# A change to a kernel

A Trainium2 kernel in Tile for eight cores. Each change is traced through the code before it is run; then its result is given, and at the end why.

## The inputs

From the reference program:

~~~python
kernel_name = 'mk_conv_preact_d1_conv_nchw256_d2cb5a'
_drawn_inputs = setup_float32
def setup_float32(seed: int = 0):
    np.random.seed(seed)
    _w = jnp.asarray
    def _rec_inputs():
        import jax
        import jax.numpy as jnp
        _gk = jax.random.key(0)
        x = -0.0003957 + 1 * jax.random.normal(jax.random.fold_in(_gk, 1), (16, 256, 56, 56), jnp.float32)
        return x
    x = _rec_inputs()
    def _L0_conv_setup():
        import jax, jax.numpy as jnp
        import numpy as np
        DIM, K, B, H, W = (256, 7, 16, 56, 56)
        EPS = 1e-05
        def _conv(x, w, pad, groups=1):
            return jax.lax.conv_general_dilated(x, w, window_strides=(1, 1), padding=[(pad, pad), (pad, pad)], dimension_numbers=('NCHW', 'OIHW', 'NCHW'), feature_group_count=groups)
        def _bn(x, g, b, m, v):
            scale = g / jnp.sqrt(v + EPS)
            bias = b - m * scale
            return x * scale[None, :, None, None] + bias[None, :, None, None]
        def _silu(x):
            return x * jax.nn.sigmoid(x)
        key = jax.random.key(0)
        ks = jax.random.split(key, 12)
        f = lambda k_, shp, s=0.05: jax.random.normal(k_, shp, jnp.float32) * s
        d = {'x': jax.random.normal(ks[0], (B, DIM, H, W), jnp.float32), 'w3': f(ks[1], (DIM, DIM, 3, 3)), 'g1': 1.0 + f(ks[2], (DIM,)), 'b1': f(ks[3], (DIM,)), 'm1': f(ks[4], (DIM,)), 'v1': jax.random.uniform(ks[4], (DIM,), jnp.float32) + 0.5, 'w1': f(ks[5], (DIM, DIM, 1, 1)), 'g2': 1.0 + f(ks[6], (DIM,)), 'b2': f(ks[7], (DIM,)), 'm2': f(ks[8], (DIM,)), 'v2': jax.random.uniform(ks[8], (DIM,), jnp.float32) + 0.5, 'dw7': f(ks[9], (DIM, 1, 7, 7)), 'dwk': f(ks[10], (DIM, 1, K, K)), 'g3': 1.0 + f(ks[11], (DIM,)), 'b3': f(ks[11], (DIM,)), 'm3': f(ks[11], (DIM,)), 'v3': jax.random.uniform(ks[11], (DIM,), jnp.float32) + 0.5}
        return d
    _L0_conv_all = _L0_conv_setup()
    _L0_conv_in = {k: v for k, v in _L0_conv_all.items() if k in ('w3', 'g1', 'b1', 'm1', 'v1', 'w1', 'g2', 'b2', 'm2', 'v2', 'dw7', 'dwk', 'g3', 'b3', 'm3', 'v3', )}
    del _L0_conv_all
    return {
        "x": x,
        "L0_conv_w3": _L0_conv_in["w3"],
        "L0_conv_g1": _L0_conv_in["g1"],
        "L0_conv_b1": _L0_conv_in["b1"],
        "L0_conv_m1": _L0_conv_in["m1"],
        "L0_conv_v1": _L0_conv_in["v1"],
        "L0_conv_w1": _L0_conv_in["w1"],
        "L0_conv_g2": _L0_conv_in["g2"],
        "L0_conv_b2": _L0_conv_in["b2"],
        "L0_conv_m2": _L0_conv_in["m2"],
        "L0_conv_v2": _L0_conv_in["v2"],
        "L0_conv_dw7": _L0_conv_in["dw7"],
        "L0_conv_dwk": _L0_conv_in["dwk"],
        "L0_conv_g3": _L0_conv_in["g3"],
        "L0_conv_b3": _L0_conv_in["b3"],
        "L0_conv_m3": _L0_conv_in["m3"],
        "L0_conv_v3": _L0_conv_in["v3"],
    }
def setup_float32(seed=0):
    import zlib
    import numpy as np
    out = dict(_drawn_inputs(seed))
    spreads = {}
    factors = {'L0_conv_b1': 3.752,
     'L0_conv_m1': 3.216,
     'L0_conv_g2': 3.666,
     'L0_conv_b2': 3.26,
     'L0_conv_m2': 3.269,
     'L0_conv_b3': 3.17,
     'L0_conv_m3': 3.018}
    for name, (base, spread) in spreads.items():
        noise = np.random.default_rng([zlib.crc32(name.encode()), seed]).standard_normal(out[name].shape)
        drawn = base * np.exp(spread * noise) if base else spread * noise
        out[name] = jnp.asarray(drawn.astype(out[name].dtype))
    for name, factor in factors.items():
        out[name] = (out[name] * factor).astype(out[name].dtype)
    return out
def setup_inputs():
    return {k: jnp.asarray(v).astype(jnp.bfloat16) for k, v in setup_float32(0).items()}
~~~

## The kernel

This version passes the check below.

~~~python
import concourse.tile as tile
from concourse import mybir, bass
from concourse.libnrt import PhysicalAddress
from concourse.masks import make_identity
from concourse.replica_groups import get_dma_mask_from_physical, logical_to_physical_core_id
BF = mybir.dt.bfloat16
F32 = mybir.dt.float32
HF = mybir.dt.float16
ET = mybir.EngineType
AF = mybir.ActivationFunctionType
ALU = mybir.AluOpType
HW = 3136
W = 56
PW = 62
NB = 7
BW = NB * W
CHUNKS = [[(0, 2), (2, 2), (4, 2), (6, 1)]] * 2 + [[(0, 1), (1, 2), (3, 2), (5, 2)], [(k, 1) for k in range(7)]]
WARM = 20
HALVES = [(0, 0), (0, 1), (1, 0), (2, 1), (2, 2)]
PAR = ["g1", "b1", "m1", "v1", "g2", "b2", "m2", "v2", "g3", "b3", "m3", "v3"]
GI = [[3, -2, -2, 1, 1, 0], [0, -2, 2, 2, -2, 0], [0, -2, -2, 4, 4, 12]]
def input_shard_spec():
    return {"x": (("core_a", "core_b", "hbm"), None, None, None)}
def arm_route(arm):
    rank = arm.logical % 8
    lead = (arm.logical - rank) % 128
    pd = logical_to_physical_core_id(lead, arm.node_id_4, trn_type="TRN2")
    mask = get_dma_mask_from_physical(arm.pa.phys, pd)
    while bin(mask).count("1") > 8:
        mask &= mask - 1
    return rank, PhysicalAddress.from_phys(pd), mask
def kernel(tc, ins, outs):
    nc = tc.nc
    out = outs[0]
    x = ins["x"]
    p_ = {k[len("L0_conv_"):]: v for k, v in ins.items() if k.startswith("L0_conv_")}
    outv = out.rearrange("n c h w -> n c (h w)")
    xv = x.rearrange("n (b p) h w -> p n b (h w)", p=128)
    units = [(i, b) for i in range(2) for b in range(2)]
    NC, NU = 4, 4
    parts = {(u, c): 2 if (u, c) in HALVES else 1 for u, cs in enumerate(CHUNKS) for c in range(len(cs))}
    width = {k: CHUNKS[k[0]][k[1]][1] * 8 * W // parts[k] for k in parts}
    gat = {(*k, h): nc.dram_tensor(f"gat{k[0]}{k[1]}{h}", [8, 128, width[k]], BF, kind="Internal")
           for k in parts for h in range(parts[k])}
    Z = nc.dram_tensor("ztab", [256, 147], BF, kind="Internal")
    with tc.sbuf_pool(name="const", bufs=1) as cp, \
            tc.sbuf_pool(name="stacks", bufs=2) as sp, \
            tc.sbuf_pool(name="small", bufs=4) as wp, \
            tc.sbuf_pool(name="evp", bufs=8) as ep, \
            tc.sbuf_pool(name="late1", bufs=1) as lp1, \
            tc.sbuf_pool(name="late", bufs=2) as lp, \
            tc.sbuf_pool(name="reps", bufs=2) as rp, \
            tc.psum_pool(name="psd", bufs=2) as psd, \
            tc.psum_pool(name="psw", bufs=2) as psw:
        xt = {u: cp.tile([128, HW], BF, name=f"xt{u[0]}{u[1]}") for u in units}
        xn = cp.tile([128, 14, NB, PW], BF, name="xn")
        Vb = [cp.tile([128, 6, 58, 14], HF, name=f"V{b}") for b in range(3)]
        V = {(0, 0): Vb[0], (0, 1): Vb[1], (1, 0): Vb[2], (1, 1): Vb[0]}
        wU = cp.tile([128, 2, 2, 3, 6, 128], HF, name="wU")
        wD = cp.tile([112, 32, 8, 56], BF, name="wD")
        dpl = [cp.tile([128, 6, 28, 14], HF, name=f"dpl{h}") for h in range(2)]
        d4 = cp.tile([128, 3, 392], HF, name="d4")
        tt = cp.tile([128, 6, 392], HF, name="tt")
        par = cp.tile([128, 12, 2], BF, name="par")
        Dn = cp.tile([128, 8, BW], BF, name="Dn")
        setup = tc.sbuf_pool(name="setup", bufs=1)
        su = setup.__enter__()
        idn = su.tile([128, 3, 6, 128], HF, name="idn")
        first = tc.sbuf_pool(name="first", bufs=1)
        su0 = first.__enter__()
        kn = su0.tile([128, 2, 2, 49], BF, name="kn")
        kz = su0.tile([128, 2, 147], BF, name="kz")
        ident = su0.tile([128, 128], BF, name="ident")
        w3r = [p.tile([128, 2304], BF, name=f"w3r{m}") for m, p in enumerate((su0, su))]
        w1r = [p.tile([128, 256], BF, name=f"w1r{m}") for m, p in enumerate((su0, su))]
        half = HW // 2
        def load_params(eng, qs, ns=range(3)):
            for n in ns:
                for q in qs:
                    eng.dma_start(out=par[:, 4 * n + q, :], in_=p_[PAR[4 * n + q]].rearrange("(b p) -> p b", p=128))
        order = tc.manual_schedule(engines={ET.SP, ET.PE, ET.DVE, ET.Activation, ET.Pool})
        order.__enter__()
        nc.scalar.dma_start(out=xt[0, 0][:, 0:half], in_=xv[:, 0, 0, 0:half])
        nc.scalar.dma_start(out=xt[0, 0][:, half:HW], in_=xv[:, 0, 0, half:HW])
        load_params(nc.sync, (3, 0), range(2))
        for n, k in enumerate(("dw7", "dwk")):
            nc.sync.dma_start(out=kn[:, n], in_=p_[k].rearrange("(b p) o kh kw -> p b (o kh kw)", p=128))
        nc.sync.dma_start(out=w3r[0][:], in_=p_["w3"][0:128].rearrange("o i kh kw -> o (i kh kw)"))
        nc.sync.dma_start(out=w1r[0][:], in_=p_["w1"][0:128].rearrange("o i kh kw -> o (i kh kw)"))
        make_identity(nc, ident[:])
        load_params(nc.gpsimd, (3, 0), [2])
        G = cp.tile([128, 128], F32, name="G")
        nc.gpsimd.memset(G[:], 0.125)
        g3d = G[:].rearrange("p (a c) -> p a c", c=8)
        nc.gpsimd.affine_select(out=g3d, in_=g3d, compare_op=ALU.is_ge, fill=0.0, base=0,
                                pattern=[[-8, 16], [0, 8]], channel_multiplier=1)
        nc.gpsimd.affine_select(out=g3d, in_=g3d, compare_op=ALU.is_ge, fill=0.0, base=7,
                                pattern=[[8, 16], [0, 8]], channel_multiplier=-1)
        mh = cp.tile([128, 8], F32, name="mh")
        nc.gpsimd.memset(mh[:], -0.5)
        nc.gpsimd.memset(xn[:, :, :, 0:3], 0.0)
        nc.gpsimd.memset(xn[:, :, :, 59:62], 0.0)
        nc.gpsimd.memset(xn[:, 0:3, 0, :], 0.0)
        nc.gpsimd.memset(xn[:, 11:14, 6, :], 0.0)
        nc.vector.memset(tt[:, 0:2], 0.0)
        nc.vector.memset(kz[:], 0.0)
        nc.vector.memset(wD[:, 0:16].bitcast(F32), 0.0)
        wz = tt[:, 0:2].rearrange("p k f -> p (k f)")
        wps = psd.tile([128, 3, 512], F32, name="psd")
        for _ in range(WARM):
            nc.tensor.matmul(wps[:, 0], lhsT=wz[:, 0:128], rhs=wz[:, 128:640], start=True, stop=True)
        warm = wp.tile([128, 1], F32, name="warm")
        nc.scalar.activation(out=warm[:], in_=ident[:, 0:1], func=AF.Silu)
        for kw_ in range(3):
            for v in range(6):
                nc.scalar.mul(out=idn[:, kw_, v, :], in_=ident[:], mul=float(GI[kw_][v]))
        def late_setup():
            for h in range(2):
                nc.gpsimd.memset(dpl[h][:, 0, :, 0:1], 0.0)
                nc.gpsimd.memset(dpl[h][:, 5, :, 13:14], 0.0)
            for b in range(2):
                v_edges(b)
        def v_edges(b):
            nc.gpsimd.memset(Vb[b][:, :, 0:1, :], 0.0)
            nc.gpsimd.memset(Vb[b][:, :, 57:58, :], 0.0)
        def later_setup():
            nc.gpsimd.memset(wD[:, 16:32].bitcast(F32), 0.0)
        def stats_a(i, b, between=None, lo=0, hi=7, st=None):
            if st is None:
                st = wp.tile([128, 7, 6], F32, name="st")
            for c in range(lo, hi):
                nc.vector.bn_stats(out=st[:, c, :], in_=xt[i, b][:, c * 448:(c + 1) * 448])
                if between:
                    between.get(c, lambda: None)()
            if hi < 7:
                return st
            mv = wp.tile([128, 2], F32, name="mv")
            nc.vector.bn_aggr(out=mv[:], in_=st[:])
            nc.vector.scalar_tensor_tensor(out=mv[:, 1:2], in0=mv[:, 0:1], scalar=mv[:, 0:1], in1=mv[:, 1:2],
                                           op0=ALU.mult, op1=ALU.add)
            return mv
        def stats_b(mv, fill=None, fill2=None, wide=False, pool=False):
            ps = (psd.tile([128, 3, 512], F32, name="psd")[:, 0] if wide else psw.tile([128, BW], F32, name="psw"))[:, 0:2]
            nc.tensor.matmul(ps, lhsT=G[:], rhs=mv[:], start=True, stop=True)
            if fill:
                fill()
            gm = wp.tile([128, 2], F32, name="gm")
            nc.vector.tensor_copy(out=gm[:], in_=ps)
            vg = wp.tile([128, 1], F32, name="vg")
            nc.vector.tensor_mul(out=vg[:], in0=gm[:, 0:1], in1=gm[:, 0:1])
            nc.vector.tensor_scalar(out=vg[:], in0=vg[:], scalar1=gm[:, 1:2], scalar2=-1.0, op0=ALU.subtract, op1=ALU.mult)
            nc.vector.tensor_scalar(out=vg[:], in0=vg[:], scalar1=0.0, scalar2=1e-5, op0=ALU.max, op1=ALU.add)
            rstd = wp.tile([128, 1], F32, name="rstd")
            nc.gpsimd.tensor_tensor(out=rstd[:], in0=vg[:], in1=mh[:, 0:1], op=ALU.pow)
            if fill2:
                fill2()
            nb = wp.tile([128, 1], F32, name="nb")
            eng = nc.gpsimd if pool else nc.vector
            eng.tensor_scalar(out=nb[:], in0=gm[:, 0:1], scalar1=rstd[:], scalar2=-1.0, op0=ALU.mult, op1=ALU.mult)
            return rstd[:], nb[:]
        def normalise(i, b, eng=nc.gpsimd):
            rstd, nb = nrm[i, b]
            x3 = xt[i, b][:].rearrange("p (k r w) -> p r k w", k=NB, r=8)
            for o_, i_ in ((xn[:, 3:11, :, 3:59], x3),
                           (xn[:, 0:3, 1:7, 3:59], x3[:, 5:8, 0:6, :]),
                           (xn[:, 11:14, 0:6, 3:59], x3[:, 0:3, 1:7, :])):
                eng.tensor_scalar(out=o_, in0=i_, scalar1=rstd, scalar2=nb, op0=ALU.mult, op1=ALU.add)
        def stack(i, b, half=None):
            if half != 1:
                stk[i, b] = sp.tile([112, 16, NB, PW], BF, name="stk")
            t = stk[i, b]
            for g in range(16) if half is None else range(8 * half, 8 * half + 8):
                nc.sync.dma_start(out=t[:, g].rearrange("p k w -> p (k w)"),
                                  in_=xn[8 * g:8 * g + 8].rearrange("p r k w -> p (r k w)"))
        def dw_table():
            nc.vector.tensor_add(out=kz[:, :, 49:98], in0=kn[:, 0], in1=kn[:, 1])
            nc.sync.dma_start(out=Z[:, :].rearrange("(b p) f -> p b f", p=128), in_=kz[:])
        def dw_weights(b):
            z = Z[:, :]
            for c in range(8):
                src = bass.AP(z.tensor, (128 * b + c) * 147, [[7, 14], [8 * 147, 16], [1, 56]])
                nc.sync.dma_start(out=wD[14 * c:14 * c + 14, 16 * b:16 * b + 16, c, :], in_=src)
        ve = cp.tile([128, 3, 2], F32, name="ve")
        rs = cp.tile([128, 3, 2], F32, name="rs")
        sc = cp.tile([128, 3, 2], F32, name="sc")
        bi = cp.tile([128, 3, 2], F32, name="bi")
        b12 = cp.tile([128, 2], F32, name="b12")
        p4 = par[:].rearrange("p (n q) b -> p n q b", q=4)
        def bn_a(lo, hi):
            nc.vector.tensor_scalar(out=ve[:, lo:hi], in0=p4[:, lo:hi, 3, :], scalar1=1e-5, scalar2=None, op0=ALU.add)
            nc.gpsimd.tensor_tensor(out=rs[:, lo:hi], in0=ve[:, lo:hi],
                                    in1=mh[:, 2 * lo:2 * hi].rearrange("p (a b) -> p a b", b=2), op=ALU.pow)
        def bn_s(lo, hi):
            nc.vector.tensor_mul(out=sc[:, lo:hi], in0=rs[:, lo:hi], in1=p4[:, lo:hi, 0, :])
        def bn_b():
            bn_s(2, 3)
            nc.vector.tensor_mul(out=bi[:], in0=sc[:], in1=p4[:, :, 2, :])
            nc.vector.tensor_sub(out=bi[:], in0=p4[:, :, 1, :], in1=bi[:])
            nc.vector.tensor_add(out=b12[:], in0=bi[:, 0, :], in1=bi[:, 1, :])
        t1 = [p.tile([128, 256], F32, name=f"t1{m}") for m, p in enumerate((su0, su))]
        def dense_scale(m):
            hv = w3r[m][:].bitcast(HF)
            if m == 0:
                for kb in range(2):
                    half_ = slice(1152 * kb, 1152 * kb + 1152)
                    nc.scalar.mul(out=hv[:, half_], in_=w3r[m][:, half_], mul=sc[:, 0, m:m + 1])
                nc.scalar.mul(out=t1[m][:], in_=w1r[m][:], mul=sc[:, 1, m:m + 1])
            else:
                nc.vector.tensor_scalar(out=hv, in0=w3r[m][:], scalar1=sc[:, 0, m:m + 1], scalar2=None, op0=ALU.mult)
                nc.vector.tensor_scalar(out=t1[m][:], in0=w1r[m][:], scalar1=sc[:, 1, m:m + 1], scalar2=None, op0=ALU.mult)
        def dense_join(m):
            c3 = w3r[m][:].bitcast(HF).rearrange("p (i t) -> p i t", t=9)[:, :, 4]
            nc.vector.tensor_add(out=c3, in0=c3, in1=t1[m][:])
        def dense_weights(m, n):
            kb, kh = divmod(n, 3)
            s3 = w3r[m][:].bitcast(HF).rearrange("p (i t) -> p i t", t=9)
            ps = psd.tile([128, 3, 512], F32, name="psd")
            for kw_ in range(3):
                lt = s3[:, kb * 128:(kb + 1) * 128, kh * 3 + kw_]
                for h in range(2):
                    lo = 1 if (h == 0 and kw_ > 0) else 0
                    hi = 2 if (h == 1 and kw_ == 1) else 3
                    nc.tensor.matmul(ps[:, h, lo * 128:hi * 128], lhsT=lt, rhs=idn[:, kw_, h * 3 + lo:h * 3 + hi, :],
                                     start=kw_ == 0, stop=kw_ == 2)
            nc.scalar.mul(out=wU[:, m, kb, kh, :, :].rearrange("p (h v) o -> p h (v o)", h=2), in_=ps[:, 0:2, 0:384], mul=1.0 / 12.0)
        def planes(i, b, h, slot, parts=range(3), pool=True):
            rstd, nb = nrm[i, b]
            d = dpl[slot]
            x4 = xt[i, b][:, h * half:(h + 1) * half].rearrange("p (h t q) -> p h t q", h=28, q=4)
            io = [(d[:, 1:5].rearrange("p k h t -> p k (h t)"), x4.rearrange("p h t q -> p q (h t)")),
                  (d[:, 0, :, 1:14], x4[:, :, 0:13, 3]),
                  (d[:, 5, :, 0:13], x4[:, :, 1:14, 0])]
            for k in parts:
                if pool:
                    nc.gpsimd.tensor_scalar(out=io[k][0], in0=io[k][1], scalar1=rstd, scalar2=nb, op0=ALU.mult, op1=ALU.add)
                else:
                    nc.scalar.activation(out=io[k][0], in_=io[k][1], func=AF.Identity, bias=nb, scale=rstd)
        def transform(i, b, h, slot, part=None):
            D = dpl[slot][:].rearrange("p k h t -> p k (h t)")
            o = V[i, b][:, :, 1 + 28 * h:29 + 28 * h, :].rearrange("p v h t -> p v (h t)")
            sub, add, ts = nc.vector.tensor_sub, nc.vector.tensor_add, nc.vector.tensor_scalar
            if part == 1:
                return transform_out(o)
            ts(out=d4[:], in0=D[:, 0:3], scalar1=4.0, scalar2=None, op0=ALU.mult)
            sub(out=tt[:, 0:2], in0=D[:, 3:5], in1=d4[:, 1:3])
            sub(out=tt[:, 2:4], in0=D[:, 3:5], in1=D[:, 1:3])
            sub(out=tt[:, 4], in0=d4[:, 0], in1=d4[:, 2])
            ts(out=tt[:, 2], in0=tt[:, 2], scalar1=2.0, scalar2=None, op0=ALU.mult)
            sub(out=tt[:, 5], in0=D[:, 5], in1=D[:, 3])
            if part is None:
                transform_out(o)
        def transform_out(o):
            sub, add = nc.vector.tensor_sub, nc.vector.tensor_add
            add(out=o[:, 1:4:2], in0=tt[:, 1:4:2], in1=tt[:, 0:3:2])
            sub(out=o[:, 2:5:2], in0=tt[:, 1:4:2], in1=tt[:, 0:3:2])
            add(out=o[:, 0], in0=tt[:, 4], in1=tt[:, 3])
            nc.vector.scalar_tensor_tensor(out=o[:, 5], in0=tt[:, 2], scalar=-2.0, in1=tt[:, 5], op0=ALU.mult, op1=ALU.add)
        def dw_step(b, stk, j):
            ps = psw.tile([128, BW], F32, name="psw")
            for d in range(7):
                for h in range(2):
                    g = 2 * j + h
                    lt = wD[:, 16 * b + g].rearrange("p c (o k) -> p k (c o)", k=7)[:, d]
                    nc.tensor.matmul(ps[64 * h:64 * h + 64, :], lhsT=lt, rhs=stk[:, g, :, d:d + W],
                                     start=d == 0, stop=d == 6, tile_position=(0, 64 * h))
            ev = ep.tile([128, BW], BF, name="ev")
            nc.scalar.copy(out=ev[:], in_=ps[:])
            return lambda: nc.sync.dma_start(out=Dn[16 * j:16 * j + 16].rearrange("p o f -> p (o f)"), in_=ev[:])
        nrm, stk = {}, {}
        ch = {}
        mv = stats_a(0, 0, {1: dw_table, 2: lambda: bn_a(0, 2), 4: lambda: bn_s(0, 2)})
        load_params(nc.gpsimd, (1, 2))
        nc.sync.dma_start(out=xt[0, 1][:], in_=xv[:, 0, 1, :])
        dw_weights(0)
        nc.sync.dma_start(out=w3r[1][:], in_=p_["w3"][128:256].rearrange("o i kh kw -> o (i kh kw)"))
        nc.sync.dma_start(out=w1r[1][:], in_=p_["w1"][128:256].rearrange("o i kh kw -> o (i kh kw)"))
        dense_scale(0)
        dense_weights(0, 0)
        nrm[0, 0] = stats_b(mv)
        bn_a(2, 3)
        normalise(0, 0, nc.vector)
        late_setup()
        stack(0, 0)
        for b in range(2):
            nc.sync.dma_start(out=xt[1, b][:], in_=xv[:, 1, b, :])
        dense_weights(0, 2)
        dense_weights(0, 3)
        dense_weights(0, 5)
        planes(0, 0, 0, 0, [0], False)
        dense_join(0)
        dense_weights(0, 1)
        dense_weights(0, 4)
        planes(0, 0, 0, 0, [1, 2], False)
        mv = stats_a(0, 1)
        mvs = {}
        def stats1(b, lo, hi):
            mvs[b] = stats_a(1, b, lo=lo, hi=hi, st=mvs.get(b))
        def stats2(b):
            nrm[1, b] = stats_b(mvs[b], pool=True)
        def dw_phase(u, slots):
            i, b = units[u]
            held = []
            for j in range(8):
                held.append(dw_step(b, stk[i, b], j))
                for f in slots.get(j, ()):
                    f()
                if u == 0 or u < NU - 1 and j >= 4:
                    for f in held:
                        f()
                    held.clear()
            return held
        def stats01():
            nrm[0, 1] = stats_b(mv, wide=True)
        def scale1():
            dense_scale(1)
            dense_join(1)
        dw_phase(0, {
            0: [stats01, lambda: transform(0, 0, 0, 0), lambda: planes(0, 1, 0, 1)],
            1: [lambda: transform(0, 1, 0, 1), lambda: normalise(0, 1)],
            2: [lambda: planes(0, 0, 1, 0, [0], False), lambda: planes(0, 1, 1, 1)],
            3: [lambda: planes(0, 0, 1, 0, [1, 2], False), scale1, lambda: transform(0, 0, 1, 0), later_setup],
            4: [lambda: transform(0, 1, 1, 1), bn_b],
        })
        first.__exit__(None, None, None)
        stack(0, 1)
        dw_weights(1)
        groups = [list(range(8))]
        def d_mm(u, c):
            i, b = units[u]
            b0, nb_ = CHUNKS[u][c]
            R, N = nb_ * 8, nb_ * 8 * 14
            ps = psd.tile([128, 3, 512], F32, name="psd")
            for kb, v in ((kb, v) for kb in range(2) for v in range(6)) if c == 0 else ((kb, v) for v in range(6) for kb in range(2)):
                for n in range(3 * kb, 3 * kb + 3):
                    kh = n % 3
                    nc.tensor.matmul(ps[:, v // 2, (v % 2) * N:(v % 2) * N + N], lhsT=wU[:, b, kb, kh, v, :],
                                     rhs=V[i, kb][:, v, b0 * 8 + kh:b0 * 8 + kh + R, :], start=n == 0 and (c > 0 or v % 2 == 0),
                                     stop=n == 5 and (c > 0 or v % 2 == 1))
            ch[u, c] = ps
        def d_ev(u, c):
            N = CHUNKS[u][c][1] * 8 * 14
            ps = ch[u, c]
            mt = lp1.tile([128, 6, 224], HF, name="m")
            m = mt[:].rearrange("p v f -> p (v f)")[:, 0:6 * N].rearrange("p (v f) -> p v f", v=6)
            nc.scalar.copy(out=m.rearrange("p (h v) f -> p h (v f)", v=2), in_=ps[:, :, 0:2 * N])
            ch[u, c] = m
        def d_a(u, c, between=None):
            N = CHUNKS[u][c][1] * 8 * 14
            m = ch[u, c]
            sd = lp1.tile([128, 4, 224], HF, name="sd")[:, :, 0:N]
            m13, m24 = m[:, 1:5:2, :], m[:, 2:5:2, :]
            nc.vector.tensor_add(out=sd[:, 0:2], in0=m13, in1=m24)
            nc.vector.tensor_sub(out=sd[:, 2:4], in0=m13, in1=m24)
            m05 = m[:, 0:6:5, :]
            hs = lp1.tile([128, 3, 224], HF, name="hs")[:, :, 0:N]
            nc.vector.tensor_scalar(out=hs[:, 0], in0=sd[:, 1], scalar1=0.5, scalar2=None, op0=ALU.mult)
            nc.vector.tensor_scalar(out=hs[:, 1], in0=sd[:, 3], scalar1=4.0, scalar2=None, op0=ALU.mult)
            nc.vector.tensor_scalar(out=hs[:, 2], in0=sd[:, 1], scalar1=2.0, scalar2=None, op0=ALU.mult)
            y4 = lp.tile([128, 4, 224], HF, name="y4")[:, :, 0:N]
            t2 = lp1.tile([128, 2, 224], HF, name="t2")[:, :, 0:N]
            nc.vector.tensor_add(out=t2, in0=m05, in1=sd[:, 0:3:2, :])
            if between:
                between()
            nc.vector.tensor_add(out=y4[:, 0:4:3, :], in0=t2, in1=hs[:, 0:2])
            nc.vector.tensor_add(out=y4[:, 1], in0=sd[:, 2], in1=sd[:, 3])
            nc.vector.tensor_add(out=y4[:, 2], in0=sd[:, 0], in1=hs[:, 2])
            ch[u, c] = y4
        def d_s1(u, c):
            b = units[u][1]
            b0, nb_ = CHUNKS[u][c]
            rep = rp.tile([128, 896], BF, name="rep")[:, 0:nb_ * 448]
            nc.scalar.activation(out=rep.rearrange("p (f q) -> p q f", q=4), in_=ch[u, c], func=AF.Silu,
                                 bias=b12[:, b:b + 1], scale=1.0)
            ch[u, c] = rep
        def d_s2(u, c):
            b = units[u][1]
            nc.scalar.activation(out=ch[u, c], in_=ch[u, c], func=AF.Silu, bias=bi[:, 2, b:b + 1], scale=sc[:, 2, b:b + 1])
        def d_x(u, c):
            xc = xt[units[u]][:, chunk_cols(u, c)]
            nc.vector.tensor_add(out=xc, in0=xc, in1=ch[u, c])
            for h in range(parts[u, c]):
                send(u, c, h)
                if (u, c, h) == (2, 2, 0):
                    open_exchange()
        def send_cols(u, c, h):
            lo = CHUNKS[u][c][0] * 448 + h * width[u, c]
            return slice(lo, lo + width[u, c])
        def chunk_cols(u, c):
            b0, nb_ = CHUNKS[u][c]
            return slice(b0 * 448, (b0 + nb_) * 448)
        rcv = {}
        flat = {"V2": Vb[2][:].rearrange("p v h t -> p (v h t)").bitcast(BF),
                "V2b": Vb[2][:].rearrange("p v h t -> p (v h t)").bitcast(BF)[:, 2240:], "V1": Vb[1][:].rearrange("p v h t -> p (v h t)").bitcast(BF), "x0": xt[0, 0][:], "x0c": xt[0, 0][:, 1792:HW],
                "x1": xt[0, 1][:], "x1b": xt[0, 1][:, 896:1792], "x1c": xt[0, 1][:, 1792:HW],
                "w0": wU[:, 0].rearrange("p a b c d -> p (a b c d)").bitcast(BF), "xn": xn[:].rearrange("p r k w -> p (r k w)"),
                "V1c": Vb[1][:].rearrange("p v h t -> p (v h t)").bitcast(BF)[:, HW:], "ttb": tt[:].rearrange("p k f -> p (k f)").bitcast(BF)[:, 896:], "d4": d4[:].rearrange("p k f -> p (k f)").bitcast(BF),
                "p0": dpl[0][:].rearrange("p k h t -> p (k h t)").bitcast(BF), "tt": tt[:].rearrange("p k f -> p (k f)").bitcast(BF),
                "p1": dpl[1][:].rearrange("p k h t -> p (k h t)").bitcast(BF)}
        pieces = {(0, 0, 0): [("V2", 5)], (0, 0, 1): [("V2b", 5)], (0, 1, 0): [("r0", 7)], (0, 1, 1): [("r0b", 7)], (0, 2, 0): [("r1", 7)],
                  (1, 0, 0): [("r0", 7)], (1, 0, 1): [("r0b", 7)],
                  (1, 1, 0): [("V1", 5)], (1, 2, 0): [("r1", 7)], (1, 3, 0): [("x0", 7)],
                  (2, 1, 0): [("p0", 5), ("d4", 2)], (2, 1, 1): [("p1", 5), ("tt", 2)],
                  (2, 2, 0): [("V1", 7)], (2, 2, 1): [("V1c", 3), ("ttb", 3)], (2, 3, 0): [("r0", 7)],
                  (3, 0, 0): [("w0", 7)], (3, 1, 0): [("r1", 7)], (3, 2, 0): [("r1b", 7)], (3, 3, 0): [("x1", 7)],
                  (3, 4, 0): [("xn", 7)], (3, 5, 0): [("x0", 7)], (3, 6, 0): [("p0", 5), ("p1", 2)]}
        def land(u, c, h):
            n, r, res = width[u, c], 1, []
            for key, m in pieces.get((u, c, h), ()):
                src = rcv[key] if key in rcv else flat[key]
                res.append((r, m, src[:, 0:m * n].rearrange("p (r f) -> p r f", f=n), True))
                r += m
            if r < 8:
                res.append((r, 8 - r, gat[u, c, h][r:8], False))
            return res
        exchanges = [[(0, 0)], [(0, 1), (0, 2), (0, 3)], [(1, 0)], [(1, 1), (1, 2), (1, 3), (2, 0)],
                     [(2, 1), (2, 2), (2, 3)], [(3, 0), (3, 1), (3, 2), (3, 3)], [(3, 4), (3, 5), (3, 6)]]
        exchanges = [[(*k, h) for k in e for h in range(parts[k])] for e in exchanges]
        blocks, ccs = [], []
        def landing(n):
            return [p[2] for k in exchanges[n] for p in land(*k)]
        def open_exchange():
            n = len(ccs)
            blocks.append(tc.collective(replica_groups=groups, shared_outs=landing(n), sems=len(exchanges[n]) + 1,
                                        alternate_barrier_sems=True, stream=f"s{n % 4}"))
            ccs.append(blocks[n].__enter__())
        unread = {}
        def send(u, c, h):
            src, dst = xt[units[u]][:, send_cols(u, c, h)], land(u, c, h)
            n = [(u, c, h) in e for e in exchanges].index(True)
            cc, chunks, final = ccs[n], exchanges[n], n == len(exchanges) - 1
            k, last = chunks.index((u, c, h)), chunks[-1] == (u, c, h)
            for at, arm in enumerate(tc.SwitchCoreId([ET.Pool], n=256)):
                rank, tpa, mask = arm_route(arm)
                if rank == 0:
                    if k == 0:
                        cc.wait_entry_barrier(synchronizes=landing(n))
                    cc.wait_inc(cc.sems[k], 7 * 8, acquire=[p[2] for p in dst])
                else:
                    r0, _, ap, sb = [p for p in dst if p[0] <= rank < p[0] + p[1]][0]
                    to = ap[:, rank - r0, :] if sb else ap[rank - r0]
                    cc.remote_dma(to, src, remote_sem=cc.sems[k], local_sem=cc.sems[-1],
                                  pid=tpa.pnc, routing_id=tpa.rid, dma_engine_mask=mask)
                    sent = unread.setdefault(at, {})
                    sent.setdefault(n, []).append((cc, bin(mask).count("1"), src))
                    for m in [m for m in sent if (last or u > 0) and (m < n or last and final)]:
                        held = sent.pop(m)
                        held[0][0].wait_inc(held[0][0].sems[-1], sum(h[1] for h in held),
                                            acquire_for_writing=[h[2] for h in held], block_collective=True)
            if k == 0:
                blocks[n].__exit__(None, None, None)
                if c == 0 and u == NU - 1:
                    open_exchange()
        def store(u, c):
            for h in range(parts[u, c]):
                store_part(u, c, h)
        def store_part(u, c, h):
            i, b = units[u]
            bsl, cs, dst = slice(b * 128, (b + 1) * 128), send_cols(u, c, h), land(u, c, h)
            ov = outv[2 + i:16:2, bsl, cs]
            for arm in tc.SwitchCoreId([ET.SP], n=256):
                if arm.logical % 8 == 0:
                    for r0, m, ap, sb in dst:
                        o = ov[r0 - 1:r0 - 1 + m]
                        nc.sync.dma_start(out=o.rearrange("n c f -> c n f") if sb else o, in_=ap)
        def own(u, lo=0, hi=HW):
            i, b = units[u]
            for arm in tc.SwitchCoreId([ET.SP], n=256):
                if arm.logical % 8 == 0:
                    nc.sync.dma_start(out=outv[i, b * 128:(b + 1) * 128, lo:hi], in_=xt[i, b][:, lo:hi])
        def d_t(u, c):
            b0, nb_ = CHUNKS[u][c]
            dv = Dn[:].rearrange("p o (k w) -> p o k w", w=W)[:, ::-1, b0:b0 + nb_, :].rearrange("p o k w -> p k o w")
            r4 = ch[u, c].rearrange("p (k o w) -> p k o w", k=nb_, o=8)
            nc.vector.tensor_add(out=r4, in0=r4, in1=dv)
        def dense_phase(u, fill={}, early=None):
            for c in range(NC):
                if not (early and c == NC - 1):
                    d_mm(u, c)
                d_ev(u, c)
                if early and c == NC - 2:
                    d_mm(u, c + 1)
                    open_exchange()
                    early()
                if c < NC - 1:
                    mid(u, c)
                for f in fill.get(c, ()):
                    f()
        def mid(u, c):
            if u == 2 and c == 0:
                d_a(u, c)
                d_s1(u, c)
                d_t(u, c)
                d_s2(u, c)
                d_x(u, c)
                return
            more = c > (1 if u == 2 else 0)
            if more:
                d_t(u, c - 1)
                d_s2(u, c - 1)
            d_a(u, c, (lambda: d_x(u, c - 1)) if more else None)
            if c < NC - 2:
                d_s1(u, c)
        def tail(u):
            def t0():
                d_s1(u, 2)
                d_t(u, 2)
                d_a(u, 3)
            def t2():
                d_s2(u, 2)
                d_x(u, 2)
            def t3():
                d_s1(u, 3)
                d_t(u, 3)
            def t4():
                d_s2(u, 3)
                d_x(u, 3)
            return [t0, t2, t3, t4]
        def st(u, c):
            return lambda: store(u, c)
        landp = tc.sbuf_pool(name="landp", bufs=1, reuse_waits="tile")
        d_mm(0, 0)
        d_ev(0, 0)
        open_exchange()
        d_a(0, 0)
        for n in range(5):
            dense_weights(1, n)
        d_s1(0, 0)
        stats1(0, 0, 2)
        d_t(0, 0)
        dense_weights(1, 5)
        d_s2(0, 0)
        stats1(0, 2, 4)
        d_x(0, 0)
        stats1(0, 4, 7)
        setup.__exit__(None, None, None)
        rcvp = landp.__enter__()
        rcv.update({f"r{k}": rcvp.tile([128, 7 * 896], BF, name=f"rcv{k}")[:] for k in range(2)})
        rcv.update({f"r{k}b": rcv[f"r{k}"][:, HW:] for k in range(2)})
        d_mm(0, 1)
        open_exchange()
        d_ev(0, 1)
        d_a(0, 1)
        d_s1(0, 1)
        d_mm(0, 2)
        stats2(0)
        planes(1, 0, 0, 0)
        normalise(1, 0)
        d_ev(0, 2)
        mid(0, 2)
        d_mm(0, 3)
        d_ev(0, 3)
        t = tail(0)
        store(0, 0)
        own(0, 0, 1792)
        store(0, 1)
        dw_phase(1, {
            0: [t[0]],
            1: [t[1], lambda: stack(1, 0, 0), st(0, 2), lambda: transform(1, 0, 0, 0, 0), lambda: planes(1, 0, 1, 1)],
            3: [t[2]],
            4: [t[3], lambda: stats1(1, 0, 7)],
            6: [lambda: v_edges(2)],
            7: [lambda: transform(1, 0, 0, 0, 1), lambda: transform(1, 0, 1, 1, 0)],
        })
        own(0, 1792, HW)
        store(0, 3)
        stack(1, 0, 1)
        open_exchange()
        dense_phase(1, {0: [lambda: stats2(1), lambda: planes(1, 1, 0, 0), lambda: planes(1, 1, 1, 1)],
                        1: [lambda: transform(1, 0, 1, 1, 1), st(1, 0)]}, lambda: normalise(1, 1))
        t = tail(1)
        store(1, 1)
        dw_phase(2, {
            0: [t[0]],
            1: [t[1], lambda: transform(1, 1, 0, 0, 0)],
            3: [t[2], lambda: own(1, 0, 1344), lambda: transform(1, 1, 0, 0, 1)],
            5: [t[3], lambda: transform(1, 1, 1, 1)],
        })
        open_exchange()
        store(1, 2)
        stack(1, 1, 0)
        own(1, 1344, HW)
        store(1, 3)
        stack(1, 1, 1)
        dense_phase(2)
        t = tail(2)
        store(2, 0)
        held = dw_phase(3, {0: [t[0]], 1: [t[1]], 3: [t[2], st(2, 1)], 4: [t[3]]})
        store(2, 2)
        for f in held:
            f()
        own(2)
        store(2, 3)
        last = len(CHUNKS[3]) - 1
        for c in range(last + 3):
            if c <= last:
                d_mm(3, c)
                d_ev(3, c)
            if 1 <= c <= last + 1:
                d_s1(3, c - 1)
            if 2 <= c:
                d_s2(3, c - 2)
            if c <= last:
                d_a(3, c, (lambda: d_t(3, c - 1)) if c else None)
            elif c == last + 1:
                d_t(3, last)
            if 2 <= c:
                d_x(3, c - 2)
        for c in range(last):
            store(3, c)
        own(3, 0, HW - 448)
        store(3, last)
        own(3, HW - 448, HW)
        landp.__exit__(None, None, None)
        order.__exit__(None, None, None)
~~~

## The check

Each version is built for the chip and then run in the instruction-level simulator with its race detector on. The run must end, and the outputs must be finite and agree with the reference within bounds. A version can fail by a data race, a semaphore race, a deadlock, NaN or inf, wrong values, a read of memory that it has not written, or a refusal by the build. The simulator fills memory that was never written with NaN and refuses most reads of bytes that still belong to an earlier tile. Tile gives a tile its slot at its first write; tiles of one tag take their slots in the order in which the code first writes them, while other ready work may be reordered; a deadlock over slots is found when the kernel is built.

## Change 1, to the kernel above

~~~diff
--- before.py
+++ after.py
@@ -400,7 +400,7 @@
                   (1, 0, 0): [("r0", 7)], (1, 0, 1): [("r0b", 7)],
                   (1, 1, 0): [("V1", 5)], (1, 2, 0): [("r1", 7)], (1, 3, 0): [("x0", 7)],
                   (2, 1, 0): [("p0", 5), ("d4", 2)], (2, 1, 1): [("p1", 5), ("tt", 2)],
-                  (2, 2, 0): [("V1", 7)], (2, 2, 1): [("V1c", 3), ("ttb", 3)], (2, 3, 0): [("r0", 7)],
+                  (2, 2, 0): [("V1", 7)], (2, 2, 1): [("V1c", 3), ("ttb", 3), ("r1b", 1)], (2, 0, 0): [("r1", 7)], (2, 3, 0): [("r0", 7)],
                   (3, 0, 0): [("w0", 7)], (3, 1, 0): [("r1", 7)], (3, 2, 0): [("r1b", 7)], (3, 3, 0): [("x1", 7)],
                   (3, 4, 0): [("xn", 7)], (3, 5, 0): [("x0", 7)], (3, 6, 0): [("p0", 5), ("p1", 2)]}
         def land(u, c, h):
@@ -412,8 +412,8 @@
             if r < 8:
                 res.append((r, 8 - r, gat[u, c, h][r:8], False))
             return res
-        exchanges = [[(0, 0)], [(0, 1), (0, 2), (0, 3)], [(1, 0)], [(1, 1), (1, 2), (1, 3), (2, 0)],
-                     [(2, 1), (2, 2), (2, 3)], [(3, 0), (3, 1), (3, 2), (3, 3)], [(3, 4), (3, 5), (3, 6)]]
+        exchanges = [[(0, 0)], [(0, 1), (0, 2), (0, 3)], [(1, 0)], [(1, 1), (1, 2), (1, 3)],
+                     [(2, 0), (2, 1), (2, 2), (2, 3)], [(3, 0), (3, 1), (3, 2), (3, 3)], [(3, 4), (3, 5), (3, 6)]]
         exchanges = [[(*k, h) for k in e for h in range(parts[k])] for e in exchanges]
         blocks, ccs = [], []
         def landing(n):
~~~

### Trace

1. The diff, hunk by hunk:
- `pieces`: (2,2,1) gains `("r1b", 1)`. A new entry (2,0,0) lands seven peers' data in `r1` instead of in DRAM `gat`.
- `exchanges`: (2,0) moves from the end of exchange 3 to the front of exchange 4. This changes the semaphore counts, the landing lists, and which send has `k == 0`.

2. Shapes.
- `CHUNKS[2]` is [(0,1),(1,2),(3,2),(5,2)], so (2,0) has width 1*8*56 = 448. (2,2) is halved, so each half is 448 wide.
- (2,0,0) takes `r1[:, 0:3136]` of 6272 columns.
- (2,2,1) takes V1c 3*448 = 1344 of 4872-3136 = 1736, ttb 1344 of 2352-896 = 1456, and r1b columns 3136..3583 of `r1`.
- Ranks are 3+3+1 = 7, so the `gat` remainder is empty.
- Within exchange 4, (2,0,0) and (2,2,1) are disjoint in `r1`. `tt` 0..895 for (2,1,1) is disjoint from `ttb`. Bounds hold and no tile is added.

3. Semaphores.
- Exchange 3 now holds (1,1,0), (1,2,0), (1,3,0), so `sems=len(exchanges[n]) + 1` gives 4.
- Exchange 4 holds 1+2+2+1 = 6 chunks, so it has 7.
- Each chunk still waits for `7 * 8` on its own `cc.sems[k]`. The local waits sum the mask bits kept in `unread`. At (2,0), n=4 and u=2, so `m < n` drains exchange 3 once. The counts close.

4. Opening order.
- Exchanges 0 and 1 open in u=0, and 2 opens before `dense_phase(1, ...)`.
- Exchange 3 opens in that phase at c=2, and 4 after `dw_phase(2, ...)`.
- Exchange 5 opens from send (2,2,0), and 6 from send (3,0).
- (2,0,0) is sent in `mid(2, 0)`, after exchange 4 opens, so `ccs[4]` exists. Its `k == 0` carries the entry wait and exit. No list is indexed before it is filled.

5. Is `r1` free when exchange 4 opens?
- Its last user is (1,2,0): `("r1", 7)` with width 896, so all 6272 columns. Rank 0 waits for those bytes in `d_x(1, 2)`, slot 1 of `dw_phase(2)`.
- The reader is `store(1, 2)`, a DMA on SP from `r1` to the output.
- The printed order is `open_exchange()` and then `store(1, 2)`.
- `open_exchange` passes `shared_outs=landing(n)`, which now includes `r1[:, 0:3136]`. Entering the block offers those bytes to the peers, covering only accesses issued before it. The store comes after.

6. Does something later hold the peers back?
- In the peers' arms the only start condition is the collective's entry, followed by `cc.remote_dma(to, src, ...)`.
- Rank 0's `cc.wait_entry_barrier(synchronizes=landing(n))` sits at send (2,0), after the store in program order. However, it runs on Pool of rank 0, and its name says it waits for the barrier. If the ready signal were given only there, the store would be covered. The library's body is not printed.
- The kernel's placement fits a signal at the open. `store(1, 1)`, which empties V1, stands before `dw_phase(2)` and so before exchange 4's open. `store(1, 0)`, which empties r0, stands in `dense_phase(1)`. `store(2, 0)` and `store(2, 1)` precede the opens that reuse such space.
- With a signal at the open, peer writes of (2,0) into `r1` and the SP read of (1,2) from `r1` have no edge. The Trainium skill's DMA page says that only a completion semaphore orders two DMAs, and no wait on this store lies between them.

7. The r1b piece, as a second place.
- Send (2,2,0) calls `open_exchange()` for exchange 5, whose landing has `(3, 1, 0): [("r1", 7)]` and `(3, 2, 0): [("r1b", 7)]`.
- Only afterwards does send (2,2,1) wait for rank 7's bytes in r1b columns 0..447. `store(2, 2)` reads them after `dw_phase(3)`.
- (3,2)'s first slot, from rank 1, covers the same columns. Rank 1's later DMA is not ordered after rank 0's store by any printed wait. This is the same kind of overlap.
- For `r1` itself, `store(2, 0)` stands before `dw_phase(3)`, so the (2,0)/(3,1) pair closes.

8. The other exchange 4 buffers.
- `p0`, `p1`, `d4` and `tt` are last used by `transform(1, 1, 1, 1)` in slot 5, before the open.
- V1 and r0 were stored earlier.
- All of these close, so only `r1` and `r1b` are exposed.

9. Weighing.
- The counts and sizes close, so a hang or a space refusal is not indicated.
- The first fault met is `r1`: it is offered to the peers for (2,0) while `store(1, 2)` has yet to read (1,2). The r1b overlap with exchange 5 follows.
- The race detector is expected to report a remote write against an unordered DMA read. The remaining doubt is where the ready signal is given.

Verdict before the run: it fails with a data race (chance of passing: 17 in 100).

### Result

The version failed with a data race.

~~~text
concourse.bass_interp.WorkerRaceCondition: Worker process crashed during simulation: 1 (exit code 1)
Worker 1 raised bass_rust.RaceCondition: Multi-core race on rcv1_1286: prior op issued by core 0, current op issued by core 3 (detected on core 0)
WRITE(rcv1_1286) without proper synchronization with prior op READ(rcv1_1286) that updates DMAHW7_88 to 240, but this WRITE only waited on DMAHW7_88 >= 208. The prior op is SDMA packets on HWDGE queue of SP (qSPDynamicHW) engines 0,1,2,3,4,5,6,7,8,9,10,11,12,13,14,15 (#117 on engine 0).
Prior Instruction I-5674 :  SP DMACopy wait:S[Pool_sequencer_88]>=4 out=[dt.bfloat16@out_set+2008832:[[3136, 128], [1605632, 7], [1, 896]]] in=[dt.bfloat16@rcv1_1286_set:[[6272, 128], [896, 7], [1, 896]]] queue=qSPDynamicHW mode=Copy oob_is_err=True cce_op=AluOpType.bypass single_packet=False ant_dge_precooked=True  update:S[DMAHW7_88]+=16 layer=timed_kernel
Current Instruction I-5861 :  PL RemoteDMAHostgenTriggerAnt wait:S[monotonic_254]>=R[Pool_monotonic_254_cnt] out=[dt.bfloat16@rcv1_1286_set+896:[[6272, 128], [1, 448]]] in=[dt.bfloat16@xt10_123_set:[[3136, 128], [1, 448]]] local_sem_update=SyncUpdate(sync_type='semaphore', id=106, ant_name='collective_5_88', update_mode='sem-add-imm', update_value=8, update_reg=None) dma_engine_masks=[65280] alu_ops=[0] n_srcs=[1] n_dsts=[1] dst_core_ids=[4] dst_routing_ids=[0] dst_write_sems=[108] dst_write_sem_names=['collective_7_88'] src_core_ids=[256] src_read_sems=[256] src_read_sem_names=['']  layer=tim [cut]
Prior Instruction Traceback:
File "kernel.py", line 579, in kernel
store(1, 2)
File "kernel.py", line 455, in store
store_part(u, c, h)
File "kernel.py", line 464, in store_part
nc.sync.dma_start(out=o.rearrange("n c f -> c n f") if sb else o, in_=ap)
~~~

## Trying a fix

Steps 5 and 6 found it: I-5674 is `store(1, 2)` reading rcv1, waiting to bring DMAHW7_88 to 240; I-5861 writes 448 columns there after seeing only 208. The store must precede the open. Step 7's r1b overlap needs mending too: swapping `x0` and `r1b` keeps both new pieces.

~~~diff
--- before.py
+++ after.py
@@ -402,6 +402,6 @@
                   (2, 1, 0): [("p0", 5), ("d4", 2)], (2, 1, 1): [("p1", 5), ("tt", 2)],
                   (2, 2, 0): [("V1", 7)], (2, 2, 1): [("V1c", 3), ("ttb", 3), ("r1b", 1)], (2, 0, 0): [("r1", 7)], (2, 3, 0): [("r0", 7)],
-                  (3, 0, 0): [("w0", 7)], (3, 1, 0): [("r1", 7)], (3, 2, 0): [("r1b", 7)], (3, 3, 0): [("x1", 7)],
-                  (3, 4, 0): [("xn", 7)], (3, 5, 0): [("x0", 7)], (3, 6, 0): [("p0", 5), ("p1", 2)]}
+                  (3, 0, 0): [("w0", 7)], (3, 1, 0): [("r1", 7)], (3, 2, 0): [("x0", 7)], (3, 3, 0): [("x1", 7)],
+                  (3, 4, 0): [("xn", 7)], (3, 5, 0): [("r1b", 7)], (3, 6, 0): [("p0", 5), ("p1", 2)]}
         def land(u, c, h):
             n, r, res = width[u, c], 1, []
@@ -576,6 +576,6 @@
             5: [t[3], lambda: transform(1, 1, 1, 1)],
         })
+        store(1, 2)
         open_exchange()
-        store(1, 2)
         stack(1, 1, 0)
         own(1, 1344, HW)
~~~

Exchange 4 is now offered after the read of `r1`. Exchange 5 takes `x0`, emptied by `store(1, 3)` before `dense_phase(2)`; exchange 6 takes `r1b` and opens after `store(2, 2)`. Both pieces are 3136 columns, so sizes and counts stay. The remaining risk is a cyclic wait, since exchange 4's readiness now depends on a store of exchange 3's data, but those sends need nothing from exchange 4. Chance of passing: 85 in 100.

The patched version passed the check.

The run confirms that no race remains in the simulator; it was not run on a chip. The patch cures the fault and keeps both new landings. It makes exchange 4's offer of `r1` come after the store of (1,2). No run tested the `x0`/`r1b` swap alone. "waiting to bring DMAHW7_88 to 240" is inexact: I-5674 waits on Pool_sequencer_88, and its completion brings DMAHW7_88 to 240.

## Why change 1 failed

The deciding rule follows from the message and the patched run together: unless something later holds the peers back, a peer's write waits only for what was issued before the open that offers its landing. In the kernel before the change, (2,0) went to `gat`, and `r1` was next offered by exchange 5, opened after `store(1, 2)`.

On a chip nothing printed shows damage; the store is issued right after the open while peers likely still have dense work to do before sending, but no edge orders the two.

The trace in hindsight. The forecast was right; steps 5 and 6 decided it. Step 8 is false for `p0`: "`p0`, `p1`, `d4` and `tt` are last used by `transform(1, 1, 1, 1)`". That call has slot 1, `dpl[1]`; `p0` is `dpl[0]`, last read by `transform(1, 1, 0, 0, 0)` in slot 1 of `dw_phase(2)`. Its conclusion stands.

Step 5's "Rank 0 waits for those bytes in `d_x(1, 2)`" is false too: `wait_inc` there only declares the count, and the later store waits. Step 3's "Each chunk still waits for `7 * 8`" and step 7's "send (2,2,1) wait for rank 7's bytes" make the same slip; the counts and the order they argue from are unaffected.

Step 6 left open where the ready is given, as the library body is not printed; the message and the patched run fit a signal at the open. The r1b fault of step 7 was not reported, as the run stopped at the first race. In the patched version exchange 5 no longer offers `r1b`; exchange 6, opened after `store(2, 2)`, does.

To carry over. When a change gives a peer's landing a buffer that was used before, check that every earlier use of those bytes, the store that empties them included, is written before the `open_exchange()` whose `shared_outs` now names them, for every piece of that exchange.
